# A change to a kernel

A Trainium2 kernel in raw Bass. Each change is traced through the code before it is run; then its result is given, and at the end why.

## The kernel

This version passes the check below. Parts that the changes do not touch are left out, as marked.

~~~python
from contextlib import ExitStack
import concourse.bass as bass
from concourse import mybir
F32 = mybir.dt.float32
BF16 = mybir.dt.bfloat16
ALU = mybir.AluOpType
ACT = mybir.ActivationFunctionType
AX_X = mybir.AxisListType.X
P = 128
HEADS = 16
HD = 16
TOPK = 16
SHIFT = 64
COMBO = 6
PARTS = 3
KROWS = COMBO * HD
BROWS = KROWS + PARTS
LOWEST = -3.4028234663852886e38
BIG = 2.0 ** 100
EPS = 1e-6
def build(nc, x, cond, ctx, w_ada, b_ada, w_qkv, b_qkv, w_so, b_so, w_q, b_q, w_kv, b_kv,
          w_co, b_co, w_m1, b_m1, w_m2, b_m2, out):
    B, L, C = x.shape
    LC = ctx.shape[1]
    HID = w_m2.shape[0]
    KC = C // P
    NT = L // P
    NK = -(-LC // P)
    KLAST = LC - (NK - 1) * P
    U = B * HEADS
    PAIRS = U // 2
    NMOD = w_ada.shape[1] // P
    QSCALE = float(HD) ** -0.5
    HC = HID // P
    with ExitStack() as top:
        used = {}
        def unique(name):
            used[name] = used.get(name, 0) + 1
            return name if used[name] == 1 else f"{name}_{used[name]}"
        def sbuf(stack, name, shape, dt=F32):
            return stack.enter_context(nc.sbuf_tensor(unique(name), shape, dt))
        def psum(stack, name, shape, dt=F32):
            return stack.enter_context(nc.psum_tensor(unique(name), shape, dt))
        fresh = []
        def sem(stack, name):
            fresh.append(stack.enter_context(nc.semaphore(unique(name))))
            return fresh[-1]
        def set_to_one(eng):
            for s in fresh:
                eng.sem_inc(s, 1)
            fresh.clear()
        s_begun = top.enter_context(nc.semaphore("s_begun"))
        def at(count):
            return count + 1
        s_held = top.enter_context(nc.semaphore("s_held"))
        qs_d = nc.dram_tensor("qs_d", [U * HD, COMBO, L], BF16)
        ks_d = nc.dram_tensor("ks_d", [U * HD, COMBO, L], BF16)
        vs_d = nc.dram_tensor("vs_d", [U, P, NT * HD], F32)
        qc_d = nc.dram_tensor("qc_d", [U * HD, COMBO, L], BF16)
        kc_d = nc.dram_tensor("kc_d", [U * HD, COMBO, LC], BF16)
        vc_d = nc.dram_tensor("vc_d", [U, P, NK * HD], F32)
        os_d = nc.dram_tensor("os_d", [2, U * HD, L], F32)
        oc_d = nc.dram_tensor("oc_d", [2, 2, U * HD, L], F32)
        xs = sbuf(top, "xs", [P, B, NT, C])
        ident = sbuf(top, "ident", [P, P])
        identb = sbuf(top, "identb", [P, P], BF16)
        negbig = sbuf(top, "negbig", [P, P], BF16)
        ones = sbuf(top, "ones", [P, P])
        modT = sbuf(top, "modT", [P, NMOD, B])
        gate = sbuf(top, "gate", [P, 3, B, C])
        mhalf = sbuf(top, "mhalf", [P, NT])
        GT = 512 // P
        NG = -(-NK // GT)
        def column(v):
            return v.rearrange("(n p) -> p n", p=P)
        def row(v):
            return v.rearrange("(o n) -> o n", o=1)
        def load_context(sp, b, cs, s_c):
            cb = ctx[bass.ds(b, 1), :, :].rearrange("o r c -> (o r) c")
            sp.dma_start(cs[:, 0:NK - 1, :],
                         cb[0:(NK - 1) * P, :].rearrange("(t p) c -> p t c", p=P)).then_inc(s_c, 16)
            sp.dma_start(cs[0:KLAST, NK - 1, :], cb[(NK - 1) * P:LC, :]).then_inc(s_c, 16)
        early = top.enter_context(ExitStack())
        wqkv = sbuf(early, "wqkv", [P, KC, 3 * C])
        wkv = sbuf(early, "wkv", [P, KC, 2 * C])
        bqk = sbuf(early, "bqk", [P, 2 * KC])
        bk = sbuf(early, "bk", [P, KC])
        bvs = sbuf(early, "bvs", [1, C])
        bvc = sbuf(early, "bvc", [1, C])
        cs = sbuf(early, "cs", [P, NK, C])
# ... lines 91 to 104 stand in the diff
            @block.sync
            def _(sp):
                set_to_one(sp)
# ... lines 108 to 115 stand in the diff
                    sp.dma_start(xs[:, b, 0:NT - 1, :],
                                 x[b, SHIFT:L - SHIFT, :].rearrange("(t p) c -> p t c", p=P)).then_inc(s_x, 16)
                    sp.dma_start(xs[0:SHIFT, b, NT - 1, :], x[b, L - SHIFT:L, :]).then_inc(s_x, 16)
                    sp.dma_start(xs[SHIFT:P, b, NT - 1, :], x[b, 0:SHIFT, :]).then_inc(s_x, 16)
                load_context(sp, 0, cs, s_c)
                sp.dma_start(wkv[:, :, :], w_kv.rearrange("(k p) n -> p k n", p=P)).then_inc(s_we, 16)
                sp.dma_start(bk[:, :], column(b_kv[0:C]), allow_slow_non_contiguous=True).then_inc(s_we, 16)
                sp.dma_start(bvc[:, :], row(b_kv[C:2 * C])).then_inc(s_we, 16)
                sp.dma_start(wqkv[:, :, :], w_qkv.rearrange("(k p) n -> p k n", p=P)).then_inc(s_we, 16)
                sp.dma_start(bqk[:, :], column(b_qkv[0:2 * C]), allow_slow_non_contiguous=True).then_inc(s_we, 16)
                sp.dma_start(bvs[:, :], row(b_qkv[2 * C:3 * C])).then_inc(s_we, 16)
                sp.wait_ge(s_x, at(48 * B))
            @block.gpsimd
            def _(pool):
                nc.gpsimd.memset(ident[:, :], 0.0).then_inc(s_id, 1)
                nc.gpsimd.memset(mhalf[:, :], -0.5)
                pool.wait_ge(s_id, at(1))
                nc.gpsimd.affine_select(out=ident[:, :], in_=ident[:, :], compare_op=ALU.not_equal,
                                        fill=1.0, base=0, pattern=[[-1, P]],
                                        channel_multiplier=1).then_inc(s_id, 1)
                pool.wait_ge(s_id, at(2))
                nc.gpsimd.tensor_copy(identb[:, :], ident[:, :]).then_inc(s_id, 1)
# ... lines 138 to 158 stand in the diff
                for n in range(3 * B):
                    dve.wait_ge(s_g, at(n + 1))
                    nc.vector.tensor_copy(gate[:, n // B, n % B, :], psG[n % 2][:, 0:C]).then_inc(s_gc, 1)
# ... lines 162 to 183 stand in the diff
            t["mv"] = sbuf(s, "mv", [P, NT, 2])
            t["ve"] = sbuf(s, "ve", [P, NT])
            t["rs"] = sbuf(s, "rs", [P, NT])
            t["xn"] = sbuf(s, "xn", [P, NT, C])
            t["hT"] = sbuf(s, "hT", [P, KC, L])
            t["psX"] = [psum(s, f"psX{k}", [P, L]) for k in range(KC)]
            for n in ("stats", "aggr", "var", "rstd", "xnorm", "turned", "hready"):
                t[n] = sem(s, "s_" + n)
            return t
        def norm_vector(dve, t, b, added=None, n=None):
            for w in range(NT):
                if added is not None:
                    dve.wait_ge(added, at(n + w + 1))
                    dve.sem_inc(s_held, 1)
                nc.vector.bn_stats(t["st"][:, w, :], xs[:, b, w, :]).then_inc(t["stats"], 1)
            for w in range(NT):
                dve.wait_ge(t["stats"], at(NT * b + w + 1))
                dve.sem_inc(s_held, 1)
                nc.vector.bn_aggr(t["mv"][:, w, :], t["st"][:, w, :]).then_inc(t["aggr"], 1)
            dve.wait_ge(t["rstd"], at(b + 1))
            dve.wait_ge(t["turned"], at(KC * NT * b))
            for w in range(NT):
                nc.vector.tensor_scalar(t["xn"][:, w, :], xs[:, b, w, :], t["mv"][:, w, 0:1],
                                        t["rs"][:, w:w + 1], ALU.subtract, ALU.mult).then_inc(t["xnorm"], 1)
        def norm_pool(pool, t, b):
            pool.wait_ge(t["aggr"], at(NT * (b + 1)))
            pool.wait_ge(t["xnorm"], at(NT * b))
            pool.sem_inc(s_held, 1)
            nc.gpsimd.tensor_scalar(t["ve"][:, :], t["mv"][:, :, 1], EPS, None, ALU.add).then_inc(t["var"], 1)
            pool.wait_ge(t["var"], at(b + 1))
            nc.gpsimd.tensor_tensor(t["rs"][:, :], t["ve"][:, :], mhalf[:, :], ALU.pow).then_inc(t["rstd"], 1)
        def norm_tensor(pe, t, b):
            pe.wait_ge(t["hready"], at(KC * b))
            for w in range(NT):
                pe.wait_ge(t["xnorm"], at(NT * b + w + 1))
                for k in range(KC):
                    nc.tensor.transpose(t["psX"][k][:, w * P:(w + 1) * P], t["xn"][:, w, k * P:(k + 1) * P],
                                        ident[:, :]).then_inc(t["turned"], 1)
        def norm_scalar(act, t, b, which, used, uses):
            act.wait_ge(t["turned"], at(KC * NT * (b + 1)))
            act.wait_ge(used, at(uses * b))
            for k in range(KC):
                nc.scalar.activation(t["hT"][:, k, :], t["psX"][k][:, :], ACT.Identity,
                                     bias=modT[:, (3 * which) * KC + k, bass.ds(b, 1)],
                                     scale=modT[:, (3 * which + 1) * KC + k, bass.ds(b, 1)]).then_inc(t["hready"], 1)
        def split_buffers(s):
            t = {"psP": [psum(s, f"psP{k}", [P, L]) for k in range(2)],
                 "T": [sbuf(s, f"T{k}", [P, L]) for k in range(2)],
                 "R": [sbuf(s, f"R{k}", [P, L]) for k in range(2)],
                 "Pt": [sbuf(s, f"Pt{k}", [P, PARTS, L], BF16) for k in range(2)]}
            for n in ("prod", "biased", "part1", "rest", "part2", "part3"):
                t[n] = sem(s, "s_" + n)
            t["parted"] = [sem(s, f"s_parted{k}") for k in range(2)]
            return t
        def split_tensor(pe, t, b, J, j, n, lhs, rhs):
            pe.wait_ge(t["biased"], at(J * b if j < 2 else J * b + j - 1))
            for k in range(KC):
                mm = nc.tensor.matmul(t["psP"][j % 2][:, 0:n], lhs(k), rhs(k), start=(k == 0), stop=(k == KC - 1))
            mm.then_inc(t["prod"], 1)
        def split_scalar(act, t, b, J, j, n, bias, scale):
            act.wait_ge(t["prod"], at(J * b + j + 1))
            act.wait_ge(t["rest"], at(J * b if j < 2 else J * b + j - 1))
            nc.scalar.activation(t["T"][j % 2][:, 0:n], t["psP"][j % 2][:, 0:n], ACT.Identity,
                                 bias=bias, scale=scale).then_inc(t["biased"], 1)
        def split_vector(dve, t, b, J, j, n, up):
            T, R, Pt = t["T"][j % 2], t["R"][j % 2], t["Pt"][j % 2]
            first = 0 if up else PARTS - 1
            g = J * b + j
            dve.wait_ge(t["biased"], at(g + 1))
            dve.wait_ge(t["parted"][j % 2], at(16 * PARTS * (J // 2 * b + j // 2)))
            nc.vector.tensor_copy(Pt[:, first, 0:n], T[:, 0:n]).then_inc(t["part1"], 1)
            dve.wait_ge(t["part1"], at(g + 1))
            dve.wait_ge(t["part3"], at(J * b if j < 2 else g - 1))
            nc.vector.tensor_tensor(R[:, 0:n], T[:, 0:n], Pt[:, first, 0:n], ALU.subtract).then_inc(t["rest"], 1)
            dve.wait_ge(t["rest"], at(g + 1))
            nc.vector.tensor_copy(Pt[:, 1, 0:n], R[:, 0:n]).then_inc(t["part2"], 1)
        def split_pool(pool, t, b, J, j, n, up):
            R, Pt = t["R"][j % 2], t["Pt"][j % 2]
            last = PARTS - 1 if up else 0
            pool.wait_ge(t["part2"], at(J * b + j + 1))
            nc.gpsimd.tensor_tensor(Pt[:, last, 0:n], R[:, 0:n], Pt[:, 1, 0:n], ALU.subtract).then_inc(t["part3"], 1)
        def split_sync(sp, t, b, J, j, n, dram, chunk, c0, up):
            sp.wait_ge(t["part3"], at(J * b + j + 1))
            sp.sem_inc(s_held, 1)
            for c, m in ((0, 3), (3, 2), (5, 1)):
                a = 0 if up else PARTS - m
                sp.dma_start(dram[bass.ds(b * C + chunk * P, P), c:c + m, c0:c0 + n],
                             t["Pt"][j % 2][:, a:a + m, 0:n]).then_inc(t["parted"][j % 2], 16)
        def add_buffers(s):
            t = {"psV": [psum(s, f"psV{k}", [P, 512]) for k in range(2)],
                 "tmp": [sbuf(s, f"tmp{k}", [P, C]) for k in range(2)]}
            for n in ("summed", "gated", "added"):
                t[n] = sem(s, "s_" + n)
            return t
        def add_tensor(pe, t, n, y, bias, lhs, rhs, chunks, first=False):
            if not first:
                pe.wait_ge(t["gated"], at(n - 1))
            ps = t["psV"][y][:, 0:C]
            nc.tensor.matmul(ps, ones[0:1, :], bias, start=True, stop=False)
            for k in range(chunks):
                mm = nc.tensor.matmul(ps, lhs(k), rhs(k), start=False, stop=(k == chunks - 1))
            mm.then_inc(t["summed"], 1)
        def add_vector(dve, t, n, y, b, w, which, first=False):
# ... lines 287 to 289 left out
            nc.vector.tensor_tensor(t["tmp"][y][:, :], t["psV"][y][:, 0:C],
                                    gate[:, which, bass.ds(b, 1), :], ALU.mult).then_inc(t["gated"], 1)
            dve.wait_ge(t["gated"], at(n + 1))
            xt = xs[:, b, w, :]
            nc.vector.tensor_tensor(xt, xt, t["tmp"][y][:, :], ALU.add).then_inc(t["added"], 1)
        def divide_buffers(s):
            t = {n: sbuf(s, n, [P, KC, L]) for n in ("oU", "oL", "oR", "oT")}
            for n in ("fetched", "inverted", "divided"):
                t[n] = sem(s, "s_" + n)
            return t
        def divide_sync(sp, t, b, dram):
            sp.wait_ge(t["divided"], at(b))
            for z, dst in enumerate((t["oU"], t["oL"])):
                sp.dma_start(dst[:, :, :], dram[z, bass.ds(b * C, C), :].rearrange("(k p) l -> p k l", p=P)
                             ).then_inc(t["fetched"], 16)
        def divide_vector(dve, t, b, k):
# ... lines 306 to 308 left out
            if k == KC - 1:
                dve.wait_ge(t["inverted"], at(KC * (b + 1)))
                nc.vector.tensor_tensor(t["oT"][:, :, :], t["oU"][:, :, :], t["oR"][:, :, :], ALU.mult
# ... lines 312 to 314 left out
        with ExitStack() as s:
# ... lines 316 to 322 left out
            psV = [psum(s, f"psV{k}", [P, 512]) for k in range(2)]
            s_bs, s_z, s_v, s_vc, s_vcd, s_vsd = (
                sem(s, n) for n in ("s_bs", "s_z", "s_v", "s_vc", "s_vcd", "s_vsd"))
            s_turned, s_ct = (sem(s, n) for n in ("s_cturned", "s_ct"))
# ... lines 327 to 330 left out
            rows = [min(P, LC - kt * P) for kt in range(NK)]
# ... lines 332 to 377 left out
            def _(dve):
# ... lines 379 to 396 left out
                nc.vector.tensor_scalar(bqks[:, 0:KC], bqk[:, 0:KC], QSCALE, None, ALU.mult).then_inc(s_bs, 1)
# ... lines 398 to 401 left out
            def _(act):
# ... lines 403 to 406 left out
                with act.Fori(0, B) as b:
                    for j in range(JC):
# ... lines 409 to 411 left out
                        for kt in beside(j):
                            act.wait_ge(s_v, at(NV * b + kt + 1))
                            nc.scalar.copy(vhc[0:rows[kt], :, kt, :],
                                           head_major(psV[kt % 2][0:rows[kt], 0:C])).then_inc(s_vc, 1)
                        if j == JC - 3:
                            norm_scalar(act, t, b, 0, s_v, NV)
                    for j in range(JC, J):
# ... lines 419 to 422 left out
                        for m in beside(j):
                            act.wait_ge(s_v, at(NV * b + m + 1))
                            nc.scalar.copy(vhs[:, :, m - NK, :], head_major(psV[m % 2][:, 0:C])).then_inc(s_vc, 1)
            @block.tensor
            def _(pe):
                pe.wait_ge(s_begun, 1)
                def context_transposes(b, start):
# ... lines 430 to 432 left out
                    for g in range(NG):
                        for k in range(KC):
                            pe.wait_ge(s_ct, at(JC * b if g == 0 else JC * b + KC * (g - 1) + k + 1))
                            for kt in range(g * GT, min(NK, (g + 1) * GT)):
                                r = rows[kt]
                                tr = nc.tensor.transpose(psX[k][:, (kt - g * GT) * P:(kt - g * GT) * P + r],
                                                         cs[0:r, kt, k * P:(k + 1) * P], ident[0:r, 0:r])
                            tr.then_inc(s_turned, 1)
                def values(b, m, r, bias, lhs, rhs):
                    pe.wait_ge(s_vc, at(NV * b if m < 2 else NV * b + m - 1))
                    nc.tensor.matmul(psV[m % 2][0:r, 0:C], ones[0:1, 0:r], bias, start=True, stop=False)
                    for k in range(KC):
                        mm = nc.tensor.matmul(psV[m % 2][0:r, 0:C], lhs(k), rhs(k), start=False, stop=(k == KC - 1))
                    mm.then_inc(s_v, 1)
                def body(b, more):
                    for j in range(JC):
# ... lines 449 to 452 left out
                        for kt in beside(j):
                            values(b, kt, rows[kt], bvc[:, :], lambda k: cT[:, k, kt * P:kt * P + rows[kt]],
                                   lambda k: wkv[:, k, C:2 * C])
# ... lines 456 to 460 left out
                    for j in range(JC, J):
# ... lines 462 to 465 left out
                        values(b, NK + w, P, bvs[:, :], lambda k: t["hT"][:, k, w * P:(w + 1) * P],
                               lambda k: wqkv[:, k, 2 * C:3 * C])
# ... lines 468 to 472 left out
        def parts_of_minus(pool, s_chain, n0, m, nm, r1, mp):
            for n in range(5):
                pool.wait_ge(s_chain, at(n0 + n))
                if n == 0:
                    pool.sem_inc(s_held, 1)
                    ins = nc.gpsimd.tensor_scalar(nm, m, -1.0, None, ALU.mult)
# ... lines 479 to 497 left out
        with ExitStack() as s:
            G = 4
# ... lines 500 to 502 left out
            Q = [sbuf(s, f"Q{k}", [P, G * L], BF16) for k in range(NS)]
            K = [sbuf(s, f"K{k}", [P, G * L], BF16) for k in range(NS)]
            V = [sbuf(s, f"V{k}", [P, G, NT * HD]) for k in range(NS)]
            VO = [sbuf(s, f"VO{k}", [P, G * NT, 4 * HD]) for k in range(NS)]
# ... lines 507 to 512 left out
            psS = [psum(s, f"psS{y}", [P, L]) for y in range(2)]
            psT = psum(s, "psT", [P, G * L], BF16)
            psB = [psum(s, f"psB{y}", [P, L]) for y in range(2)]
            psO = [psum(s, f"psO{y}", [P, L]) for y in range(2)]
            s_ld = [sem(s, f"s_ld{k}") for k in range(NS)]
            s_st = [sem(s, f"s_st{r}") for r in range(G // 2)]
            (s_set, s_vo, s_sc, s_mx, s_chain, s_mt, s_qb, s_b, s_e, s_pv, s_ol) = (
                sem(s, n) for n in ("s_set", "s_vo", "s_sc", "s_mx", "s_chain", "s_mt", "s_qb", "s_b", "s_e",
# ... lines 521 to 529 left out
            def _(sp):
                set_to_one(sp)
                def load(g, k):
                    rows = bass.ds(g * (G * HD), G * HD)
                    for dst, src in ((K[k], ks_d), (Q[k], qs_d)):
                        sp.dma_start(dst[0:KROWS, :].rearrange("r (u l) -> r u l", l=L),
                                     src[rows, :, :].rearrange("(u d) c l -> (d c) u l", d=HD)).then_inc(s_ld[k], 16)
# ... lines 537 to 599 left out
            def _(act):
                def body(g, k, i, left):
                    for j in range(G):
# ... lines 603 to 606 left out
                        if j % 2:
# ... lines 608 to 610 left out
                            nc.scalar.copy(OL[r][:, :], psO[r][0:4 * HD, :]).then_inc(s_ol, 1)
                groups(act, body)
            @block.tensor
            def _(pe):
                def scores(g, i, y, j):
# ... lines 616 to 618 left out
                    for w in range(NT):
                        c = slice(j * L + w * P, j * L + (w + 1) * P)
                        mm = nc.tensor.matmul(psS[j % 2][:, w * P:(w + 1) * P], Q[y][0:KROWS, c], K[y][0:KROWS, c],
                                              start=True, stop=True)
                    mm.then_inc(s_sc, 1)
                def maxima(g, y):
                    pe.wait_ge(s_chain, at(5 * (g + 1)))
                    for w in range(G * NT):
                        tr = nc.tensor.transpose(psT[0:PARTS, w * P:(w + 1) * P], mp[y % 2][:, w, :], identb[:, :])
                    tr.then_inc(s_mt, 1)
                def shifted(g, y, j):
# ... lines 630 to 633 left out
                    for w in range(NT):
                        c = slice(j * L + w * P, j * L + (w + 1) * P)
                        mm = nc.tensor.matmul(psB[j % 2][:, w * P:(w + 1) * P], K[y][0:BROWS, c], Q[y][0:BROWS, c],
                                              start=True, stop=True)
                    mm.then_inc(s_b, 1)
                def product(g, y, j):
# ... lines 640 to 645 left out
                    for w in range(NT):
                        mm = nc.tensor.matmul(psO[j // 2][0:4 * HD, w * P:(w + 1) * P], VO[y][:, j * NT + w, :],
# ... lines 648 to 650 left out
                    mm.then_inc(s_pv, 1)
# ... lines 652 to 668 left out
        def cross_attention():
# ... lines 670 to 680 left out
            rows = [min(P, LC - kt * P) for kt in range(NK)]
            with ExitStack() as s:
                Q = [sbuf(s, f"Q{k}", [P, L], BF16) for k in range(NS)]
                K = [sbuf(s, f"K{k}", [P, LC], BF16) for k in range(NS)]
                V = [sbuf(s, f"V{k}", [P, NK, HD]) for k in range(NS)]
                VO = [sbuf(s, f"VO{k}", [P, NK, 2 * HD]) for k in range(NS)]
# ... lines 687 to 704 left out
                N = [[sbuf(s, f"N{r}_{w}", [P, LCE], BF16) for w in range(NT)] for r in range(2)]
                psS = psum(s, "psS", [P, 4 * 512])
                psT = psum(s, "psT", [P, 1024], BF16)
                psB = [psum(s, f"psB{k}", [P, 512]) for k in range(2)]
                psO = psum(s, "psO", [P, 512])
                s_ld = [sem(s, f"s_ld{k}") for k in range(NS)]
                s_st = [sem(s, f"s_st{y}") for y in range(2)]
                (s_set, s_vo, s_sc, s_ev, s_pick, s_own, s_runs, s_top, s_most, s_ok, s_redo, s_chain, s_mt, s_qb, s_b, s_e, s_pv,
                 s_ol) = (sem(s, n) for n in (
# ... lines 714 to 727 left out
                def _(sp):
# ... lines 729 to 758 left out
                    sp.dma_start(bm1[:, :], column(b_m1), allow_slow_non_contiguous=True).then_inc(s_wl, 16)
# ... lines 760 to 765 left out
                def _(pool):
# ... lines 767 to 776 left out
                    def front(u, k):
# ... lines 778 to 782 left out
                        nc.gpsimd.tensor_tensor(both[:, :], cnt[r][:, :, 0], cnt[r][:, :, 1], ALU.add
                                                ).then_inc(s_chain, 1)
                        pool.wait_ge(s_chain, at(8 * u + 1))
                        nc.gpsimd.tensor_tensor(half[:, :], both[:, 0:2], both[:, 2:4], ALU.add).then_inc(s_chain, 1)
                        pool.wait_ge(s_chain, at(8 * u + 2))
                        nc.gpsimd.tensor_tensor(mp[r][:, 0, 0:1], half[:, 0:1], half[:, 1:2], ALU.add
# ... lines 789 to 811 left out
                def _(dve):
# ... lines 813 to 831 left out
                    def choice(u, r, w, part):
# ... lines 833 to 847 left out
                        else:
                            dve.wait_ge(s_top, at(FT * n + 3))
                            dve.sem_inc(s_held, 1)
                            nc.vector.tensor_scalar(reach[:, :, :], cands[w][:, :, :], b[:, 7:8], 0.0, ALU.is_ge,
                                                    ALU.add, accum_out=cnt[r][:, w, 0:1]).then_inc(s_top, 1)
                            nc.vector.tensor_scalar(reach8[:, :], cands[w][:, :, 7], b[:, 7:8], 0.0, ALU.is_ge,
                                                    ALU.add, accum_out=cnt[r][:, w, 1:2]).then_inc(s_top, 1)
# ... lines 855 to 916 left out
                def _(act):
                    def copy_scores(u, r, w):
                        act.wait_ge(s_sc, at(NT * u + w + 1))
                        nc.scalar.copy(S[r][w][:, 0:LC], psS[:, 0:LC]).then_inc(s_ev, 1)
                    def exps(u, k, tiles):
                        for kt in tiles:
                            act.wait_ge(s_pv, at(NK * u if k == 0 and kt < NW else NK * u + kt - NW + 1))
                            act.wait_ge(s_b, at(NK * u + kt + 1))
                            nc.scalar.activation(W[0:rows[kt], (k * NK + kt) % NW, :], psB[kt % 2][0:rows[kt], :],
                                                 ACT.Exp).then_inc(s_e, 1)
                    def rows_into_q(u, k):
                        act.wait_ge(s_mt, at(u + 1))
                        nc.scalar.copy(Q[k][KROWS:CROWS, :], psT[0:1 + PARTS, 0:L]).then_inc(s_qb, 1)
                    def step(u, k, i, left):
# ... lines 931 to 939 left out
                        if k % 2:
# ... lines 941 to 943 left out
                            nc.scalar.copy(OL[y][:, :], psO[:, :]).then_inc(s_ol, 1)
# ... lines 945 to 951 left out
                def _(pe):
                    def scores(u, w, k, i):
# ... lines 954 to 956 left out
                        for c in range(0, LC, 512):
                            n = min(512, LC - c)
                            mm = nc.tensor.matmul(psS[:, c:c + n], Q[k][0:KROWS, w * P:(w + 1) * P],
                                                  K[k][0:KROWS, c:c + n], start=True, stop=True)
                        mm.then_inc(s_sc, 1)
                    def maxima(u, r):
                        pe.wait_ge(s_chain, at(8 * (u + 1)))
                        for w in range(NT):
                            tr = nc.tensor.transpose(psT[0:1 + PARTS, w * P:(w + 1) * P], mp[r][:, w, :],
                                                     identb[:, :])
                        tr.then_inc(s_mt, 1)
                    def shifted(u, k, kt):
                        r, m = k % 2, rows[kt]
# ... lines 970 to 972 left out
                        for w in range(NT):
                            mm = nc.tensor.matmul(psB[kt % 2][0:m, w * P:(w + 1) * P], N[r][w][:, kt * P:kt * P + m],
                                                  negbig[:, :], start=False, stop=True,
                                                  skip_group_check=True)
                        mm.then_inc(s_b, 1)
                    def product(u, k, kt):
                        r, m = k % 2, rows[kt]
# ... lines 980 to 1012 left out
        with ExitStack() as s:
# ... lines 1014 to 1016 left out
            wso = sbuf(s, "wso", [P, KC, C])
            bso = sbuf(s, "bso", [1, C])
            wq = sbuf(s, "wq", [P, KC, C])
            bq = sbuf(s, "bq", [P, KC])
            bqs = sbuf(s, "bqs", [P, KC])
            s_w, s_bs = (sem(s, n) for n in ("s_w", "s_bs"))
# ... lines 1023 to 1025 left out
            def _(sp):
                set_to_one(sp)
                sp.sem_inc(s_begun, 1)
                sp.dma_start(wso[:, :, :], w_so.rearrange("(k p) n -> p k n", p=P)).then_inc(s_w, 16)
                sp.dma_start(bso[:, :], row(b_so)).then_inc(s_w, 16)
                sp.dma_start(wq[:, :, :], w_q.rearrange("(k p) n -> p k n", p=P)).then_inc(s_w, 16)
                sp.dma_start(bq[:, :], column(b_q), allow_slow_non_contiguous=True).then_inc(s_w, 16)
# ... lines 1033 to 1053 left out
            def _(dve):
                dve.wait_ge(s_begun, 2)
                dve.wait_ge(s_w, at(64))
                nc.vector.tensor_scalar(bqs[:, :], bq[:, :], QSCALE, None, ALU.mult).then_inc(s_bs, 1)
# ... lines 1058 to 1082 left out
            def _(pe):
                pe.wait_ge(s_begun, 2)
                pe.wait_ge(s_w, at(64))
# ... lines 1086 to 1102 left out
        wco = sbuf(top, "wco", [P, KC, C])
        bco = sbuf(top, "bco", [1, C])
        wm1 = sbuf(top, "wm1", [P, KC, 2 * HID])
        bm1 = sbuf(top, "bm1", [P, 2 * HC])
        wm2 = sbuf(top, "wm2", [P, HC, C])
        bm2 = sbuf(top, "bm2", [1, C])
        s_wl = sem(top, "s_wl")
        odd = [sbuf(top, f"odd{z}", [P, KC, L]) for z in range(2)]
        s_odd = sem(top, "s_odd")
        def fetch_both(sp, b):
            sp.wait_ge(o["divided"], at(B + b))
            sp.sem_inc(s_held, 1)
            for z in range(2):
                for a, dst in enumerate(((o["oU"], o["oL"])[z], odd[z])):
                    sp.dma_start(dst[:, :, :], oc_d[a, z, bass.ds(b * C, C), :]
                                 .rearrange("(k p) l -> p k l", p=P)).then_inc(s_odd, 16)
        def add_parts(pool, b):
            pool.wait_ge(s_odd, at(16 * 4 * (b + 1)))
            pool.sem_inc(s_held, 1)
            for even, z in ((o["oU"], 0), (o["oL"], 1)):
                nc.gpsimd.tensor_tensor(even[:, :, :], even[:, :, :], odd[z][:, :, :], ALU.add
                                        ).then_inc(o["fetched"], 16)
        cross_attention()
        with ExitStack() as s:
# ... lines 1127 to 1130 left out
            psA = [psum(s, f"psA{k}", [P, L]) for k in range(2)]
            psU = [psum(s, f"psU{k}", [P, L]) for k in range(2)]
            s_u, s_sa, s_gl, s_out = (sem(s, n) for n in ("s_u", "s_sa", "s_gl", "s_out"))
# ... lines 1134 to 1165 left out
            def _(dve):
# ... lines 1167 to 1171 left out
                def glu(b, j):
                    n = HC * b + j
                    dve.wait_ge(s_sa, at(n + 1))
                    nc.vector.scalar_tensor_tensor(out=uT[:, j, :], in0=psU[j % 2][:, :],
                                                   scalar=bm1[:, HC + j:HC + j + 1], in1=SA[j % 2][:, :],
                                                   op0=ALU.add, op1=ALU.mult).then_inc(s_gl, 1)
# ... lines 1178 to 1212 left out
            def _(pe):
# ... lines 1214 to 1219 left out
                def up(b, j):
                    pe.wait_ge(s_gl, at(HC * b if j < 2 else HC * b + j - 1))
                    for ps, c in ((psA, j * P), (psU, HID + j * P)):
                        for k in range(KC):
                            mm = nc.tensor.matmul(ps[j % 2][:, :], wm1[:, k, c:c + P], t["hT"][:, k, :],
                                                  start=(k == 0), stop=(k == KC - 1))
                    mm.then_inc(s_u, 1)
# ... lines 1227 to 1267 left out
~~~

## The check

Each version is built for the chip and then run in the instruction-level simulator with its race detector on. The run must end, and the outputs must be finite and agree with the reference within bounds. A version can fail by a data race, a semaphore race, a deadlock, NaN or inf, wrong values, a read of memory that it has not written, or a refusal by the build. The simulator fills memory that was never written with NaN and refuses most reads of bytes that still belong to an earlier tile.

## Change 1, to the kernel above

~~~diff
--- before.py
+++ after.py
@@ -91,14 +91,18 @@
         s_we, s_c = (sem(early, n) for n in ("s_we", "s_c"))
         with ExitStack() as s:
             wa = sbuf(s, "wa", [P, KC, NMOD * P])
-            bac = sbuf(s, "bac", [P, NMOD])
             bar = sbuf(s, "bar", [1, NMOD * P])
             condT = sbuf(s, "condT", [P, KC, B])
             sl = sbuf(s, "sl", [P, KC, B])
-            slb = sbuf(s, "slb", [P, KC, B, P])
+            rows = sbuf(s, "rows", [B, NMOD * P])
+            sel = sbuf(s, "sel", [B, B, P])
+            NR = -(-NMOD * P // 512)
+            wide = [min(512, NMOD * P - n * 512) for n in range(NR)]
+            columns = [n for n in range(NMOD) if n // KC % 3 != 2]
+            psR = [psum(s, f"psR{k}", [B, 512]) for k in range(2)]
             psM = psum(s, "psM", [P, 512 // B, B])
             psG = [psum(s, f"psG{k}", [P, 512]) for k in range(2)]
-            s_x, s_w, s_sl, s_slb = (sem(s, n) for n in ("s_x", "s_w", "s_sl", "s_slb"))
+            s_x, s_w, s_sl, s_sel, s_r, s_rc = (sem(s, n) for n in ("s_x", "s_w", "s_sl", "s_sel", "s_r", "s_rc"))
             s_one, s_id, s_m, s_mc, s_g, s_gc = (sem(s, n) for n in
                                                  ("s_one", "s_id", "s_m", "s_mc", "s_g", "s_gc"))
             block = s.enter_context(nc.Block())
@@ -108,8 +112,6 @@
                 for k in range(KC):
                     sp.dma_start(condT[:, k, :], cond[:, k * P:(k + 1) * P].rearrange("b p -> p b"),
                                  allow_slow_non_contiguous=True).then_inc(s_w, 16)
-                sp.dma_start(bac[:, :], b_ada.rearrange("(n p) -> p n", p=P),
-                             allow_slow_non_contiguous=True).then_inc(s_w, 16)
                 sp.dma_start(bar[:, :], b_ada.rearrange("(o n) -> o n", o=1)).then_inc(s_w, 16)
                 sp.dma_start(wa[:, :, :], w_ada.rearrange("(k p) n -> p k n", p=P)).then_inc(s_w, 16)
                 for b in range(B):
@@ -138,21 +140,24 @@
                 nc.gpsimd.tensor_scalar(negbig[:, :], ident[:, :], -BIG, None, ALU.mult).then_inc(s_id, 1)
             @block.scalar
             def _(act):
-                act.wait_ge(s_w, at(16 * (KC + 3)))
+                act.wait_ge(s_w, at(16 * (KC + 2)))
                 nc.scalar.activation(sl[:, :, :], condT[:, :, :], ACT.Silu).then_inc(s_sl, 1)
+                for n in range(NR):
+                    act.wait_ge(s_r, at(n + 1))
+                    nc.scalar.copy(rows[:, n * 512:n * 512 + wide[n]], psR[n % 2][:, 0:wide[n]]).then_inc(s_rc, 1)
             @block.vector
             def _(dve):
                 nc.vector.memset(ones[:, :], 1.0).then_inc(s_one, 1)
-                dve.wait_ge(s_sl, at(1))
                 dve.wait_ge(s_one, at(1))
-                for k in range(KC):
-                    for b in range(B):
-                        nc.vector.tensor_scalar(slb[:, k, b, :], ones[:, :], sl[:, k, b:b + 1], None,
-                                                ALU.mult).then_inc(s_slb, 1)
+                dve.wait_ge(s_id, at(2))
+                for b in range(B):
+                    nc.vector.tensor_scalar(sel[:, b, :], ones[0:B, :], ident[0:B, b:b + 1], None, ALU.mult
+                                            ).then_inc(s_sel, 1)
                 dve.wait_ge(s_m, at(1))
-                for b in range(B):
-                    nc.vector.tensor_tensor(modT[:, :, b], psM[:, 0:NMOD, b], bac[:, :], ALU.add).then_inc(s_mc, 1)
-                dve.wait_ge(s_mc, at(B))
+                for g in range(3):
+                    nc.vector.tensor_copy(modT[:, 3 * g * KC:(3 * g + 2) * KC, :],
+                                          psM[:, 3 * g * KC:(3 * g + 2) * KC, :]).then_inc(s_mc, 1)
+                dve.wait_ge(s_mc, at(3))
                 for part in (1, 4, 7):
                     m = modT[:, part * KC:(part + 1) * KC, :]
                     nc.vector.tensor_scalar(m, m, 1.0, None, ALU.add).then_inc(s_mc, 1)
@@ -162,22 +167,27 @@
             @block.tensor
             def _(pe):
                 pe.wait_ge(s_sl, at(1))
-                for n in range(NMOD):
+                pe.wait_ge(s_one, at(1))
+                for n in range(NR):
+                    if n >= 2:
+                        pe.wait_ge(s_rc, at(n - 1))
+                    ps, cols = psR[n % 2][:, 0:wide[n]], slice(n * 512, n * 512 + wide[n])
+                    nc.tensor.matmul(ps, ones[0:1, 0:B], bar[:, cols], start=True, stop=False)
                     for k in range(KC):
-                        mm = nc.tensor.matmul(psM[:, n, :], wa[:, k, n * P:(n + 1) * P], sl[:, k, :],
-                                              start=(k == 0), stop=(k == KC - 1))
-                mm.then_inc(s_m, 1)
-                pe.wait_ge(s_slb, at(KC * B))
+                        mm = nc.tensor.matmul(ps, sl[:, k, :], wa[:, k, cols], start=False, stop=(k == KC - 1))
+                    mm.then_inc(s_r, 1)
+                pe.wait_ge(s_rc, at(NR))
+                for n in columns:
+                    tr = nc.tensor.transpose(psM[:, n, :], rows[:, n * P:(n + 1) * P], ident[0:B, 0:B])
+                tr.then_inc(s_m, 1)
+                pe.wait_ge(s_sel, at(B))
                 for n in range(3 * B):
                     g, b = n // B, n % B
                     cols = slice((3 * g + 2) * C, (3 * g + 3) * C)
                     if n >= 2:
                         pe.wait_ge(s_gc, at(n - 1))
-                    nc.tensor.matmul(psG[n % 2][:, 0:C], ones[0:1, :], bar[:, cols], start=True, stop=False)
-                    for k in range(KC):
-                        mm = nc.tensor.matmul(psG[n % 2][:, 0:C], slb[:, k, b, :], wa[:, k, cols],
-                                              start=False, stop=(k == KC - 1))
-                    mm.then_inc(s_g, 1)
+                    nc.tensor.matmul(psG[n % 2][:, 0:C], sel[:, b, :], rows[:, cols], start=True, stop=True
+                                     ).then_inc(s_g, 1)
         def norm_buffers(s):
             t = {}
             t["st"] = sbuf(s, "st", [P, NT, 6])
~~~

### Trace

1. The diff, hunk by hunk.
 - Allocation: `bac` and `slb` go. `rows` [B, NMOD*P], `sel` [B, B, P] and PSUM `psR` (two tiles [B, 512]) arrive, with the constants `NR`, `wide`, `columns`. `s_slb` is replaced by `s_sel`, `s_r`, `s_rc`.
 - Sync: the `bac` DMA is removed, so `s_w` gets one increment of 16 fewer.
 - Scalar: the `s_w` wait becomes `at(16 * (KC + 2))`, and NR copies psR -> rows raise `s_rc`.
 - Vector: `sel` is built from `ones` and `ident` after `s_id`. `modT` is filled by three copies from `psM`, and the `s_mc` wait becomes `at(3)`.
 - Tensor: NR row matmul groups go into `psR`, transposes of `rows` through `ident` go into `psM`, and the gates come from `sel` x `rows`.

2. Sizes. `HEADS * HD` = 256, and the dram tensors `[U * HD, ...]` addressed by `b * C` give C = 256, so KC = 2. The gate slices reach `(3*2+3)*C` = 2304 columns, so NMOD = 18. NR = ceil(2304/512) = 5 and `wide` = 512, 512, 512, 512, 256. `columns` keeps n with n//2 % 3 != 2: 0-3, 6-9, 12-15. PSUM holds psR 2 banks, psM 1 and psG 2, 5 of 8. In SBUF `rows` adds 9216 bytes per partition, while `slb` (1024*B) becomes `sel` (512*B). B and LC are not printed, so no total can be formed; the growth is small against 208 KiB.

3. Does the `s_w` count match? The DMAs on it are condT for k = 0 and 1, `bar` and `wa`: 4 x 16 = 64. The wait is at(16*4) = 65, with 1 from `set_to_one`, so it needs every increment. All four have landed before Silu. PE waits `s_sl` at(1), so its reads of `sl`, `bar` and `wa` follow through ACT. This closes.

4. Row groups on PE. `ones[0:1, 0:B]` needs DVE's memset: `pe.wait_ge(s_one, at(1))` covers it. The output is [B, wide[n]] fp32, at most 512 columns in one bank, with contraction of 1 and then 128 partitions. `start=True` is only on the bias matmul. For n = 0, 1 there is no wait and the banks are fresh. For n = 2, `s_rc` at(1) means copy 0 has drained psR[0]. For n = 4, at(3) means copy 2 has drained psR[0] again. ACT copy n waits `s_r` at(n+1), the closing matmul of group n. No bank has two engines at once. The last slice is 2048 to 2304, within `rows`.

5. Can these waits cycle? PE n = 2 needs ACT copy 0, which needs group 0, already issued. PE then waits `s_rc` at(5), satisfied by copies 0-4. DVE's `sel` needs only `s_one` and `s_id`; its `s_m` wait comes after `sel`; PE's `s_sel` wait comes after `s_m` is raised. Pool waits on nothing but its own increments and sync's `set_to_one` in the printed lines. There is no cycle.

6. Transposes: `nc.tensor.transpose(psM[:, n, :], rows[:, n * P:(n + 1) * P], ident[0:B, 0:B])`. Two inputs are read. `rows` is written by ACT and `pe.wait_ge(s_rc, at(NR))` orders all five copies before it. Shapes: in [B, 128], identity [B, B], out [128, B], all fp32.

7. Who orders `ident` before that read? Pool writes it twice: `memset(ident, 0.0)` (`s_id` count 1), then `affine_select(out=ident...)` (`s_id` count 2). The PE waits before the transposes, all printed in the diff, are `s_sl` at(1), `s_one` at(1), `s_rc` at(1), at(2), at(3), and `s_rc` at(5). Each is followed back:
 - `s_sl` comes from ACT's Silu, behind `s_w`, which is raised by sync's DMAs. Those are issued without any wait on Pool in the printed lines.
 - `s_one` comes from DVE's memset of `ones`, its first instruction, ahead of `dve.wait_ge(s_id, at(2))`.
 - `s_rc` comes from ACT's copies, behind `s_r` from PE and `s_w`.
 None passes through `s_id`. The one path that does is DVE's `s_id` wait, then `sel`, then `s_sel`, and PE waits `s_sel` at(B) only after the last transpose. The sync lines (108-115) are those of hunk 2, which contains only DMAs.

8. Did the old PE code need such a wait? It read only `wa`, `sl`, `ones`, `bar` and `slb`, never `ident`. The transposes are therefore the first reads of `ident` on PE within this block. The architecture page of the Trainium skill says engines run in parallel and synchronize only through semaphores, so Pool's `affine_select` and the PE read are unordered. In time, Pool probably finishes long before `wa` arrives, so the values would probably be right; that is a timing accident, not an edge.

9. DVE reads. `ones[0:B, :]` follows `s_one`; `ident[0:B, b:b+1]` follows `s_id` at(2), i.e. after `affine_select`. `sel[:, b, :]` then has row b all ones and the other rows zero, so `sel.T @ rows` broadcasts row b to 128 partitions. PE waits `s_sel` at(B) before use. Correct.

10. `modT` copies: g = 0 takes columns 0-3, g = 1 takes 6-9, g = 2 takes 12-15, exactly the transposed ones. `s_m` rides on the last transpose, and matmuls complete in program order per the TensorE page. Gate columns 4, 5, 10, 11, 16, 17 of `modT` stay unwritten; `norm_scalar` reads parts 3*which and 3*which+1 only, so never those. Parts 1, 4, 7 (columns 2-3, 8-9, 14-15) get +1 after `s_mc` at(3). The bias has already entered through `bar`, so `bac` is not missed.

11. Gates: n >= 2 waits `s_gc` at(n-1), matching DVE's `s_gc` increments on psG[n % 2]. `rows[:, cols]` is 256 wide, fp32, one matmul with start and stop. This closes.

12. Weighing. Arithmetic, counts, banks and legality hold on the printed lines. The standing fault is step 7: PE reads `ident[0:B, 0:B]` with nothing ordering Pool's memset and `affine_select` before it. The missing edge exists on every schedule, so the race detector should report it even when the values come out right. A wrong-value outcome would need Pool to be very late and ranks below. The forecast is a data race on `ident` between Pool and the tensor engine.

Verdict before the run: it fails with a data race (chance of passing: 7 in 100).

### Result

The version failed with a data race.

~~~text
RaceCondition: Single-core race (core 0)
READ(ident) without proper synchronization with prior op WRITE(ident) which is Pool instruction #8, but this READ is only synchronized with Pool instructions through #4.
Prior Instruction I-96 :  PL TensorScalarAffineSelect out=[dt.float32@ident_set:[[128, 128], [1, 128]]] in=[R[Pool_val_1065353216_97], dt.float32@ident_set:[[128, 128], [1, 128]]] base=0 pattern=[[-1, 128]] channel_multiplier=1 compare_op=AluOpType.not_equal fill_value=nan  update:S[s_id]++1
Current Instruction I-180 :  PE Matmult wait:S[s_rc]>=6 out=[dt.float32@psM_set:[[512, 128], [1, 4]]] in=[dt.float32@ident_set:[[128, 4], [1, 4]], dt.float32@rows_set:[[2304, 4], [1, 128]]] start_tensor_calc=True stop_tensor_calc=True is_transpose=True tile_size=(32, 128) tile_position=(0, 0) 
~~~

## Trying a fix

Step 7 found this fault. The READ of `ident` is PE's first transpose, I-180, waiting only for `s_rc>=6`; the prior WRITE is Pool instruction #8, `affine_select` I-96. PE's knowledge of Pool ends at #4, so PE needs its own `s_id` wait.

~~~diff
--- before.py
+++ after.py
@@ -178,4 +178,5 @@
                     mm.then_inc(s_r, 1)
                 pe.wait_ge(s_rc, at(NR))
+                pe.wait_ge(s_id, at(2))
                 for n in columns:
                     tr = nc.tensor.transpose(psM[:, n, :], rows[:, n * P:(n + 1) * P], ident[0:B, 0:B])
~~~

Pool's second `s_id` increment sits on `affine_select`, so `at(2)` orders both writes of `ident` before all transposes. Pool's later increments follow its own wait for that count, so they do not race with the new wait, and Pool waits for nothing from PE, so no cycle arises. No memory is added. What remains is a second fault hidden by the first, in the four-partition transposes or the gate values; the traced counts and slices make that unlikely. Chance of passing: 90 in 100.

The patched version passed the check.

The run confirms that the one added wait closes the race on `ident` and that no second fault stood behind it in the simulator; the patched version was not run on a chip. It cures the fault. The whole change is kept, and the overlap given up is that of the transposes with Pool's first writes of `ident`, which the read requires. Moving PE's existing wait for `s_sel` ahead of the transposes would order the same read, since DVE raises `s_sel` only after its own wait `dve.wait_ge(s_id, at(2))` (not run).

## Why change 1 failed

A semaphore wait orders a read only behind work whose completion reaches the reader through signals already awaited. The rule comes from the check's message and the Trainium skill's architecture page: engines run in parallel and synchronize only through semaphores. Before the change these PE lines needed no such edge, since they never read `ident`. A chip has the same unordered read. Pool is likely to finish before the large `wa` load, but nothing guarantees it (not run).

The trace in hindsight. Step 7 decided it, and step 8 gave the supporting fact that the old PE code never read `ident`. The message prints four partitions for `rows`, so B, left open in step 2, is 4. The patched version keeps the row groups, `sel`, the `modT` copies and the counts, so steps 3 to 5 and 9 to 11 hold in the simulator. The remark in step 8 that Pool probably finishes first remains a guess about timing; no printed result settles it.

To carry over. When a change gives an engine its first read of a constant built by another engine, trace that engine's earlier waits back to the constant's last write. A third engine's wait on that write helps only if a signal that it raises after that wait is awaited before the read; `s_one`, which DVE raises before its `s_id` wait, does not count.
